# A change to a kernel

A Trainium2 kernel in raw Bass. Each change is traced through the code before it is run; then its result is given, and at the end why.

## The kernel

This version passes the check below. Parts that the changes do not touch are left out, as marked.

~~~python
from contextlib import ExitStack
import numpy as np
import concourse.bass as bass
from concourse import mybir
F32 = mybir.dt.float32
F32R = mybir.dt.float32r
BF16 = mybir.dt.bfloat16
U32 = mybir.dt.uint32
I32 = mybir.dt.int32
U8 = mybir.dt.uint8
ALU = mybir.AluOpType
ACT = mybir.ActivationFunctionType
AX = mybir.AxisListType
P = 128
B, S, D = 4, 1024, 256
NCTX, DCTX = 77, 192
H, DH = 4, 64
PR = H // 2
TPB = S // P
QT = 4
QW = QT * P
NKT = TPB + 1
NCP = NCTX + 1
NK = S + NCP
VW = DH + 1
VP = 3 * DH
NSC = 3
E, TOPK, G, TG, CAP = 64, 8, 8, 4, 256
EG = E // G
I = 128
ROUTE_SCALE = 2.5
NTOK = B * S
DUMP = CAP
ROW = D + 1 + E
LN_EPS = 1e-5
RMS_EPS = 1e-8
BIG = 1e30
MAGIC = 0x5F3759DF
SIDE = 3
RING = 8
PLANES = 3
JOIN_PARTS = 4
W_FREE = (16, 22, 39)
W_BUFS = W_FREE[-1]
NPR = 3
KEY_PAIRS = (NKT + 1) // 2
NORMED = {(B - 1, 0): ((0, 2), (2, 4)), (B - 1, 1): ((0, 2), (2, 3), (3, 4))}
CHOSEN = {(B - 1, 0): ((0, 2), (2, 4))}
BY_QUERIES = ((B - 1, 1),)
def key_order(b):
    return (0, 1, 2, 3, 4, 5, 6, 7, TPB) if b == 0 else (4, 5, 6, 7, 0, 1, 2, 3, TPB)
COST = {"z": {"act": 0.6}, "ln_turn": {"pe": 0.25, "act": 0.95}, "qk": {"pe": 1.75, "act": 1.2},
# ... lines 53 to 63 left out
SCORES, VALUES, COPIES = {"pe": 0.95, "act": 1.2}, {"pe": 1.75}, {"act": 2.4}
SLOT = 2.4
STATS_PIECES = 9
CHOICE = ("gates", "group_sums", "groups", "mask_groups", "bar_groups", "best", "replace", "chosen",
          "count", "pos", "slots", "slot_ids", "weights", "scale_weights")
CHOICE_TIME = {"gates": 0.9, "group_sums": 2.2, "groups": 0.85, "mask_groups": 1.4, "bar_groups": 0.45,
               "best": 0.75, "replace": 1.2, "chosen": 0.45, "count": 0.9, "pos": 0.9, "slots": 1.4, "slot_ids": 0.4,
               "weights": 1.2, "scale_weights": 0.65}
ENGINES = ("pe", "act", "dve", "pool", "sp")
UNITS = {"ln_turn": (1, "act"), "qk": (1, "act"), "v": (1, "act"), "q_turn": (1, "act"), "k_turn": (1, "act"),
         "max": (2, "dve"), "max_ctx": (2, "dve"), "qb": (2, "act"), "proj": (1, "dve"), "hn_turn": (1, "act"),
         "logits": (1, "act"), "pos": (1, "dve")}
PATIENCE = 0.3
FILLS = 5
HALF_SCATTERS = 16 * QT * TOPK
PHASE = 2 * NKT * PR
KEY_PACE = 4
ROOM = 1
LAST_MAXIMA = ((0, 12), (17, 29), (33, 50))
LAST_ROUTES = ((0, 0, 37), (0, 2, 43), (1, 0, 56))
ROUTE_PACE = 6
START = -60
class Plan:
# ... lines 87 to 89 left out
        order = [(b, x, pr) for b in range(B) for x in range(2) for pr in range(PR)]
# ... lines 91 to 144 left out
    def fill(self, g, cost):
        for e, c in cost.items():
            at = g
            while c > 0:
                have = self.load.get((e, at), 0.0)
                part = min(c, max(SLOT - have, 0.0))
                self.load[(e, at)] = have + part
                c -= part
                at += 1
    def put(self, t, first, after=(), room=ROOM):
        first = max([first, self.newest.get(t[0], first)] + [self.at[k] + hop for k, hop in after])
        cost = COST[t[0]]
        def over(g):
            return max([0.0] + [self.load.get((e, g), 0.0) + c - SLOT for e, c in cost.items()])
        g = min(range(first, first + room + 1), key=over)
        self.slots.setdefault(g, []).append(t)
        for e, c in cost.items():
            self.load[(e, g)] = self.load.get((e, g), 0.0) + c
        self.at[t] = self.newest[t[0]] = g
        return g
    def chain(self, tasks, first, after=(), pace=0):
        for n, t in enumerate(tasks):
            self.put(t, first + int(pace * n), after)
            after = [(t, 0 if n + 1 < len(tasks) and set(COST[tasks[n + 1][0]]) == set(COST[t[0]]) else 1)]
        return after
    def scales(self, blk, first):
        self.chain([("scale", *blk, q) for q in range(2)], first + 1, pace=2)
    def stats(self, b, first):
        self.put(("x_next", b), first, [(("z", b - 1, TPB), 1)])
        self.chain([("stats", b, n) for n in range(STATS_PIECES)], first, [(("x_next", b), 4)])
# ... lines 175 to 207 left out
        after = [(("neg", *self.last_blk), 1)] if first > 0 else []
# ... lines 209 to 215 left out
    def route(self, half, first):
# ... lines 217 to 226 left out
        pace = 1.0 if half < (B - 2, 1) and x else 0.5
        for n in range(QT * TOPK):
            self.last_scatter = first + int(pace * n)
            self.slots.setdefault(self.last_scatter, []).append(("scat", b, x, n // TOPK, n % TOPK))
    def add(self, kind, *args):
        if kind == "scores":
            self.steps.append(args)
            if args[3] == 0:
                self.blocks.append(args[:3])
        self.tasks.append((kind, *args))
    def row_tasks(self, b, x, q0, q1):
        out = [("proj", b, x, t) for t in range(q0, q1)]
        out += [("hn_scale", b, x, n, q0, q1) for n in range(4)]
        out += [("hn", b, x, t) for t in range(q0, q1)]
        for t in range(q0, q1):
            out.append(("hn_turn", b, x, t))
            if t > q0:
                out.append(("logits", b, x, t - 1))
        return out + [("logits", b, x, q1 - 1)]
    def choice_tasks(self, b, x, q0, q1):
        return [(kind, b, x, q0, q1) for kind in CHOICE] + [("scat", b, x, q, k) for q in range(q0, q1)
                                                             for k in range(TOPK)]
    def route_tasks(self, b, x):
        out = [t for tiles in NORMED.get((b, x), ((0, QT),)) for t in self.row_tasks(b, x, *tiles)]
        last = out.index(("hn", b, x, QT - 1))
        out[last + 1:last + 1] = [("store", b, x), ("residual", b, 1) if x == 0 else ("residual", b + 1, 0)]
        for part in CHOSEN.get((b, x), ((0, QT),)):
            out += [(kind, b, x, *part) for kind in CHOICE]
        return out
    def normed_with(self, b, x, q):
        return next(k for k in NORMED.get((b, x), ((0, QT),)) if k[0] <= q < k[1])
    def needs(self, t):
        kind = t[0]
        def made(b, j, each=NKT, of=1):
            return each * b + key_order(b).index(j) // of
        def tile_at(at):
            return at // NKT, key_order(at // NKT)[at % NKT]
        if kind in ("z", "ln_turn", "qk", "v", "q_turn", "k_turn"):
            b, j = t[1:]
            at, pair = made(b, j), made(b, j, KEY_PAIRS, 2)
            two_before = tile_at(at - 2) if at >= 2 else None
            mine = key_order(b).index(j) // 2
        if kind == "z":
# ... lines 270 to 373 left out
        elif kind == "hn":
            b, x, q = t[1:]
            yield "act", 0.42, [("hn_scale", b, x, 3, *self.normed_with(b, x, q), "dve")] + (
                [("scat", b - 1, x, QT - 1, TOPK - 1, "pool", 3.5)] if b else [])
        elif kind == "hn_turn":
            n = self.rank[t]
# ... lines 380 to 386 left out
        elif kind in CHOICE:
# ... lines 388 to 398 left out
            if kind == "slot_ids" and b and not q0:
                done.append(("scat", b - 1, x, QT - 1, TOPK - 1, "pool", 3.5))
            yield "dve", CHOICE_TIME[kind] * (0.36 + 0.16 * (q1 - q0)), done
        elif kind == "scat":
# ... lines 403 to 443 left out
    def behind(self, t, e):
        if t == ("residual", 0, 0) and e == "pool":
            return [("qb", 0, 0, 0, "act")]
        if t == ("stats", 1, 0):
            return [("neg", 0, 0, 0, "dve")]
        if e == "pe" and t[0] == "max" and t[1:4] == (0, 0, 0) and t[5] == 0:
            return [("ln_turn", 0, TPB, "pe")]
        if e == "pe" and t[0] in ("max", "max_ctx") and t[1:4] == (0, 0, 1):
            return [("qb", 0, 0, 0, "pe")]
        return []
    def paced(self, b, x, q, k):
        if (b, x) < (B - 2, 0):
            return NKT * PR * (2 * b + x + 2) + (TOPK * q + k) // 2
    def normed(self, at):
        b, pair = at // KEY_PAIRS, at % KEY_PAIRS
        return ("norm_q" if pair < KEY_PAIRS - 1 else "norm", b, pair, "pool")
    def schedule(self):
# ... lines 461 to 482 left out
        self.order = {e: [] for e in ENGINES}
        banks = [None] * SIDE
        filled = 0
        self.units = []
        def ready(e, n, t, time, done):
            at = free[e]
            for k in done:
# ... lines 490 to 492 left out
                if k not in end:
                    return None
                at = max(at, end[k] + late)
            if e == "pe" and t[0] in UNITS:
                for i in range(UNITS[t[0]][0]):
                    last = banks[(filled + i) % SIDE]
                    if last:
                        if last not in end:
                            return None
                        at = max(at, end[last] + 0.06)
            return at
        best = {}
        while any(queues[e] for e in ENGINES):
            for e in ENGINES:
                if e in best:
                    continue
                can = [(ready(e, *k[-1]), k[-1]) for k in queues[e].values()]
                can = [k for k in can if k[0] is not None]
                if can:
                    soon = min(k[0] for k in can)
                    best[e] = min((k for k in can if k[0] <= soon + PATIENCE), key=lambda k: k[1][0])
            e = min(best, key=lambda k: best[k][0])
            at, (n, t, time, done) = best[e]
            queues[e][t[0]].pop()
            if not queues[e][t[0]]:
                del queues[e][t[0]]
            free[e] = end[(*t, e)] = at + time
            self.order[e].append(t)
            if e == "pe" and t[0] in UNITS:
                count, by = UNITS[t[0]]
                for i in range(count):
                    banks[filled % SIDE] = (*t, by)
                    filled += 1
                self.units += [t] if count == 1 else [(*t, i) for i in range(count)]
            best = {}
        self.end = end
def build(nc, a, out):
    with ExitStack() as ctx:
        def sem(name):
            return ctx.enter_context(nc.semaphore(name))
        slot_rows = nc.dram_tensor("slot_rows", [E * CAP, ROW], F32).ap()
        sums = [nc.dram_tensor(f"sum{n}", [NTOK + DUMP, D], F32).ap() for n in range(1, PLANES)]
        names = ["x_loaded", "ctx_loaded", "wqkv_in", "wkvx_in", "qk_g_in", "misc_in", "mask_loaded", "mask_made", "ctx_masked",
                 "const_made", "empty_made", "pads_made", "filled", "vec_step", "pool_step", "stats_done", "z_made", "unit_full",
                 "emptied_act", "emptied_vec", "squares_summed", "rs_made", "normed", "hi_made", "lo_made", "ql_made",
                 "kb_copied0", "kb_copied1", "neg_made", "scores_full", "probs_made", "values_done",
                 "o_copied", "o_scaled", "xres_loaded", "xres_based", "x2_stored", "hn_scaled", "hn_made", "sel_made",
                 "slots_made", "rows_made", "scattered0", "scattered1",
                 *[f"w_early{n}" for n in range(3)], *[f"w_loaded{n}" for n in range(W_BUFS)],
                 *[f"x_in{n}" for n in range(RING)], "rows_turned", "turned_copied", "gate_up", "silu_made", "h_made",
                 "y_full", "y_made", *[f"added{n}" for n in range(PLANES)], *[f"sums{n}_in" for n in range(JOIN_PARTS)],
                 *[f"out{n}_in" for n in range(JOIN_PARTS)], "summed", "stored_out"]
        program(nc, a, out, slot_rows, sums, {n: sem(n) for n in names}, ctx)
def rsqrt(v, link, x, shifted, y, t, pieces=range(4)):
    if 0 in pieces:
        link(v.tensor_scalar(shifted, x.bitcast(U32), 1, None, ALU.logical_shift_right))
        link(v.tensor_scalar(y.bitcast(I32), shifted, -1.0, float(MAGIC), ALU.mult, ALU.add))
    for n in pieces:
        if n > 0:
            link(v.scalar_tensor_tensor(t, y, -0.5, y, ALU.mult, ALU.mult))
            link(v.tensor_tensor(t, t, x, ALU.mult))
            link(v.scalar_tensor_tensor(y, t, 1.5, y, ALU.add, ALU.mult))
def layernorm_stats(v, link, s, m, b, piece):
    eps_v, scale, scale2, half, shifted = (m[n] for n in ("st_v", "ln_s", "st_r", "st_t", "st_i"))
    mean, var = m["mv"][:, :, 0], m["mv"][:, :, 1]
    lat = slice(0, TPB)
    if piece < 3:
# ... lines 560 to 572 left out
    elif piece == 4:
        link(v.tensor_scalar(eps_v[:], var, LN_EPS, None, ALU.add))
        rsqrt(v, link, eps_v[:], shifted[:], scale[:], half[:], (0, 1))
    elif piece == 5:
        rsqrt(v, link, eps_v[:], shifted[:], scale[:], half[:], (2, 3))
    elif piece == 6:
        link(v.tensor_tensor(eps_v[:, lat], scale[:, lat], scale[:, lat], ALU.mult))
        link(v.tensor_tensor(eps_v[:, lat], eps_v[:, lat], var[:, lat], ALU.mult))
        link(v.tensor_scalar(eps_v[:, lat], eps_v[:, lat], LN_EPS, None, ALU.add))
        rsqrt(v, link, eps_v[:, lat], shifted[:, lat], scale2[:, lat], half[:, lat], (0,))
    elif piece == 7:
        rsqrt(v, link, eps_v[:, lat], shifted[:, lat], scale2[:, lat], half[:, lat], (1, 2))
    else:
        rsqrt(v, link, eps_v[:, lat], shifted[:, lat], scale2[:, lat], half[:, lat], (3,))
        link(v.tensor_tensor(scale[:, lat], scale[:, lat], scale2[:, lat], ALU.mult))
        v.scalar_tensor_tensor(m["ln_nb"][:], mean, -1.0, scale[:], ALU.mult, ALU.mult).then_inc(s["stats_done"], 1)
def program(nc, a, out, slot_rows, sums, s, ctx):
    def sb(name, shape, dt=F32):
        return ctx.enter_context(nc.sbuf_tensor(name, shape, dt))
    with ExitStack() as first:
        def sb_first(name, shape, dt=F32):
            return first.enter_context(nc.sbuf_tensor(name, shape, dt))
        pool_mem = sb_first("pool", [P, PR * NKT * VP + TPB * D + 4 * 2 * D])
        K = [sb_first("K0", [P, H, NK], F32R), sb_first("K1", [P, H, NK], F32R)]
# ... lines 597 to 602 left out
        xres = sb_first("xres", [P, QT, D])
        sq = sb_first("sq", [P, 2, 2 * H, DH])
        st = sb_first("st", [P, 2, 2, H, 2 * DH], F32R)
        Kb = sb_first("Kb", [VW, H, NK], F32R)
        qbT = [sb_first("qbT0", [VW, 2, QW], F32R), sb_first("qbT1", [VW, 2, QW], F32R)]
        wqkv = sb_first("wqkv_s", [P, 2, 3 * D])
        wkvx = sb_first("wkvx_s", [DCTX // 2, 2, 2 * D])
        rows = [sb_first("rows0", [P, QT, ROW]), sb_first("rows1", [P, QT, ROW])]
        reused = (pool_mem, *K, Q0, *Q1, QL0, *QL1, V1, probs, oT, xres, sq, st, Kb, *qbT, wqkv, wkvx, *rows)
        sizes = [int(np.prod(k.shape[1:])) for k in reused]
    (pool_2, K0_2, K1_2, Q0_2, Q1a_2, Q1b_2, QL0_2, QL1a_2, QL1b_2, V1_2, probs_2, oT_2, xres_2, sq_2, st_2,
     Kb_2, qbT0_2, qbT1_2, wqkv_2, wkvx_2, rows0_2, rows1_2) = (
        sb(f"again{n}", [P, size]) for n, size in enumerate(sizes))
    wo = sb("wo_s", [P, PR, D])
    gate = sb("gate_s", [P, 2, E])
    gate_bias = sb("gate_bias_s", [P, E])
    bo = sb("bo_s", [P, D])
    ln_g, ln_b = sb("ln_g_s", [P, 2]), sb("ln_b_s", [P, 2])
    lx_g, lx_b = sb("lx_g_s", [DCTX // 2, 2]), sb("lx_b_s", [DCTX // 2, 2])
    qk_g = sb("qk_g_s", [P, 2 * DH])
    gam = sb("gam", [P, H, DH])
    ident = sb("ident", [P, P])
    tri = sb("tri", [P, P], BF16)
    ones = sb("ones_b", [P, P], BF16)
    slot_base = sb("slot_base", [P, E])
    token_id = sb("token_id", [P, TPB])
    x_at, raw_at = PR * NKT * VP, PR * NKT * VP + TPB * D
    V = [pool_mem[:, 0:x_at].rearrange("p (g t d) -> p g t d", g=PR, t=NKT), V1[:]]
    den = sb("den", [P, QW])
    xin = pool_mem[:, x_at:raw_at].rearrange("p (t d) -> p t d", t=TPB)
    xctx = sb("xctx", [NCTX, DCTX])
    mask_u8 = sb("mask_u8", [NCTX, B], U8)
    mask_bias = sb("mask_bias", [NCTX, B])
    kept, masked = sb("kept", [P, B, NCP], U8), sb("masked", [P, B, NCP], U8)
    ctx_first = sb("ctx_first", [P, H, NCP])
    bn = sb("bn", [P, NKT, 6])
    mv = sb("mv", [P, NKT, 2])
    st_v, st_t, st_r = (sb(n, [P, NKT]) for n in ("st_v", "st_t", "st_r"))
    st_i = sb("st_i", [P, NKT], U32)
    ln_s, ln_nb = sb("ln_s", [P, NKT]), sb("ln_nb", [P, NKT])
    z = sb("z", [P, 2, D])
    lnT = sb("lnT", [P, 2, 2, P])
    raw = pool_mem[:, raw_at:].rearrange("p (s c a h d) -> p s c a h d", s=2, c=2, a=2, h=H)
    rs_v, rs_y, rs_t = (sb(n, [P, 2, 2, 2, H]) for n in ("rs_v", "rs_y", "rs_t"))
    rs_i = sb("rs_i", [P, 2, 2, 2, H], U32)
    mp = sb("mp", [P, 2, QT, 3])
    mx = sb("mx", [P, 2, QT])
    bnC, mvC = sb("bnC", [P, QT, 6]), sb("mvC", [P, QT, 2])
    c_v, c_y, c_t, c_nb = (sb(n, [P, QT]) for n in ("c_v", "c_y", "c_t", "c_nb"))
    c_i = sb("c_i", [P, QT], U32)
    hnT = sb("hnT", [P, 2, 2, P])
    sc, sfc, rep, sel, wsel = (sb(n, [P, QT, E]) for n in ("sc", "sfc", "rep", "sel", "wsel"))
    th, key = sb("th", [P, QT, E]), wsel
# ... lines 656 to 658 left out
    gs, pen = (sb(n, [P, QT, G]) for n in ("gs", "pen"))
    gm8, v8, k8, adj = (sb(n, [P, QT, 8]) for n in ("gm8", "v8", "k8", "adj"))
    g4, gr = sb("g4", [P, QT, 8]), sb("gr", [P, QT, 8])
    selb = sb("selb", [P, QT, E], BF16)
    carry = sb("carry", [P, QT + 1, E], BF16)
    wden = sb("wden", [P, QT])
    slot_idx = [sb("slot_idx0", [P, QT, 8], U32), sb("slot_idx1", [P, QT, 8], U32)]
    ps_s = ctx.enter_context(nc.psum_tensor("ps_s", [P, NSC, QW], F32))
    ps_o = ctx.enter_context(nc.psum_tensor("ps_o", [P, 2, QW], F32))
    ps_u = ctx.enter_context(nc.psum_tensor("ps_u", [P, SIDE, 512], F32))
    m = locals()
    def parts(t, count, size):
        return [t[:, size * n:size * (n + 1)] for n in range(count)]
    w_at = parts(pool_2, 8, 3 * D) + parts(K0_2, 5, 3 * D) + parts(Q1a_2, 2, 3 * D) + parts(QL1a_2, 1, 3 * D)
    w_at += parts(Q0_2, 2, 3 * D) + parts(QL0_2, 1, 3 * D) + parts(sq_2, 1, 3 * D) + parts(st_2, 2, 3 * D)
    w_at += parts(K1_2, 5, 3 * D) + parts(Kb_2, 5, 3 * D) + parts(probs_2, 4, 3 * D) + parts(Q1b_2, 2, 3 * D)
    w_at += parts(qbT1_2, 1, 3 * D)
    xr = parts(wqkv_2, 2, 2 * ROW) + parts(wkvx_2, 1, 2 * ROW) + parts(rows0_2, 2, 2 * ROW)
    xr += parts(rows1_2, 2, 2 * ROW) + parts(qbT0_2, 1, 2 * ROW)
    xr = [k.rearrange("p (t r) -> p t r", t=2) for k in xr]
    y_out = [k.rearrange("p (t d) -> p t d", t=2) for k in parts(V1_2, 6, 2 * D) + parts(oT_2, 2, 2 * D)]
    xT = [k.rearrange("p (c q) -> p c q", c=2) for k in parts(QL1b_2, 2, 2 * CAP)]
    silu, hid = parts(xres_2, 4, CAP)[0:2], parts(xres_2, 4, CAP)[2:4]
    size = NTOK // P // JOIN_PARTS * D
    sum_at = [parts(K1_2, 2, size) + parts(Q0_2, 1, size) + parts(Q1a_2, 1, size),
              parts(pool_2, 3, size) + parts(Kb_2, 1, size), parts(K0_2, 2, size) + parts(Kb_2, 2, size)[1:]
              + parts(Q1b_2, 1, size)]
    row_ids = sb("row_ids", [P, RING, 2], U32)
    ps_x, ps_g, ps_y = (k.rearrange("p b (t q) -> p b t q", t=2) for k in (ps_s[:, 0:2], ps_u[:, 0:2], ps_o[:, 0:2]))
    slots_dram = slot_rows.rearrange("(e p t) r -> e p t r", p=P, t=2)
    plan = Plan()
    units, steps, blocks = plan.units, plan.steps, plan.blocks
    unit_no = {u: i for i, u in enumerate(units)}
    step_no = {u: i for i, u in enumerate(steps)}
    block_no = {u: i for i, u in enumerate(blocks)}
    logit_units = [u for u in units if u[0] == "logits"]
    turn_units = [u for u in units if u[0] == "hn_turn"]
    pos_units = [u for u in units if u[0] == "pos"]
    scaled_no = {(t[4], *t[1:3]): n for n, t in enumerate(t for t in plan.tasks if t[0] == "hn_scale" and t[3] == 3)}
    part_no = {(*u[1:3], q): n for n, u in enumerate(pos_units) for q in range(u[3], u[4])}
    def owner(u):
        return "vec" if UNITS[u[0]][1] == "dve" else "act"
    emptied = [0] * len(units)
    for e in ("act", "dve"):
        n = 0
        for t in plan.order[e]:
            if t[0] in UNITS and UNITS[t[0]][1] == e:
                for u in [t] if UNITS[t[0]][0] == 1 else [(*t, i) for i in range(2)]:
                    n += 1
                    emptied[unit_no[u]] = n
    def bank(u):
        return ps_u[:, unit_no[u] % SIDE, :]
    def wait_full(eng, u):
        eng.wait_ge(s["unit_full"], unit_no[u] + 1)
    def wait_empty(eng, u):
        eng.wait_ge(s["emptied_" + owner(u)], emptied[unit_no[u]])
    def wait_block(eng, blk):
        eng.wait_ge(s["values_done"], NKT * (block_no[blk] + 1))
    def rows_of(j):
        return P if j < TPB else NCTX
    def queries(b, x):
        return (Q0, QL0) if x == 0 else (Q1[b % 2], QL1[b % 2])
    quarters = st[:].rearrange("p c a (g e) d -> p (c a g) (e d)", e=2).rearrange("p k (f d) -> p k f d", f=4)
    def of_block(b, x, n, k):
        return (k // 2, 2 * n + k % 2) if (b, x) in BY_QUERIES else (n, k)
    def raw_pairs(at):
        return raw[:, at % 2].rearrange("p c a (g e) d -> p (c a g) e d", e=2)
    def made(b, j, each=NKT, of=1):
        return each * b + key_order(b).index(j) // of
    def of_tiles(pair):
        return slice(0, 4 * PR) if pair < KEY_PAIRS - 1 else slice(2 * PR, 3 * PR)
    def ql_count(at):
        return (KEY_PAIRS - 1) * (at // KEY_PAIRS) + min(at % KEY_PAIRS + 1, KEY_PAIRS - 1)
    def keys_of(pair):
        return slice(2 * PR, of_tiles(pair).stop)
    def norms(r, at, pair):
        flat = r[:, at % 2].rearrange("p c a h -> p (c a h)")
        return flat if pair < KEY_PAIRS - 1 else flat[:, 2 * H:3 * H]
    x_dram = a["x"].rearrange("(b t p) d -> b p t d", b=B, p=P)
    out_dram = out[0:NTOK, :].rearrange("(b t p) d -> b p t d", b=B, p=P)
    empty = rows[0][:, 0:2, :]
    with ExitStack() as inner, nc.Block() as block:
        inner.enter_context(nc.allow_non_contiguous_dma(reason="small constants"))
        @block.sync
        def _(sp):
            def fill_slots(half):
                mine = slice(half * E // 2, (half + 1) * E // 2)
                sp.dma_start(slot_rows.rearrange("(e p t) r -> p e (t r)", p=P, t=2)[:, mine, :],
                             empty.rearrange("p t r -> p (t r)").unsqueeze(1).to_broadcast([P, E // 2, 2 * ROW])
                             ).then_inc(s["filled"], 16)
            def copy_kb(b, pr):
                for h in range(2 * pr, 2 * pr + 2):
                    high = slice(0, DH) if h % 2 == 0 else slice(DH, 2 * DH)
                    sp.dma_start(Kb[0:DH, h, 0:NK].bitcast(F32), K[b % 2][high, h, :].bitcast(F32)
                                 ).then_inc(s[f"kb_copied{pr}"], 16)
            sp.dma_start(xin, x_dram[0]).then_inc(s["x_loaded"], 16)
            sp.dma_start(xctx[:], a["ctx"][0]).then_inc(s["ctx_loaded"], 16)
            for dst, src in ((ln_g, a["ln_g"]), (ln_b, a["ln_b"]), (wqkv, a["wqkv"])):
                sp.dma_start(dst[:], src).then_inc(s["wqkv_in"], 16)
            sp.dma_start(qk_g[:], a["qk_g"].to_broadcast([P, 2 * DH])).then_inc(s["qk_g_in"], 16)
            for dst, src in ((lx_g, a["lx_g"]), (lx_b, a["lx_b"]), (wkvx, a["wkvx"])):
                sp.dma_start(dst[:], src).then_inc(s["wkvx_in"], 16)
            sp.dma_start(mask_u8[:], a["mask_col"].rearrange("b n o -> n (b o)")).then_inc(s["mask_loaded"], 16)
            sp.dma_start(kept[:, :, 0:NCTX], a["mask_row"].rearrange("b o n -> o b n").to_broadcast([P, B, NCTX])
                         ).then_inc(s["mask_loaded"], 16)
            sp.dma_start(bo[:], a["bo"].to_broadcast([P, D])).then_inc(s["misc_in"], 16)
            sp.dma_start(gate_bias[:], a["gate_bias"].to_broadcast([P, E])).then_inc(s["misc_in"], 16)
            sp.dma_start(wo[:], a["wo"]).then_inc(s["misc_in"], 16)
            sp.dma_start(gate[:], a["gate"]).then_inc(s["misc_in"], 16)
            sp.wait_ge(s["empty_made"], 1)
            fill_slots(0)
            for t in plan.order["sp"]:
                kind = t[0]
                if kind == "kv_done":
# ... lines 773 to 778 left out
                    if b == 0:
                        copy_kb(0, 1)
                        fill_slots(1)
                        sp.dma_start(out[NTOK:NTOK + DUMP, :].rearrange("(p t) d -> p t d", t=2),
                                     rows[1][:, 0:2, 0:D]).then_inc(s["filled"], 16)
                        for plane in sums:
                            sp.dma_start(plane.rearrange("(p t) d -> p t d", p=P),
                                         rows[1][:, 0:1, 0:D].to_broadcast([P, (NTOK + DUMP) // P, D])
                                         ).then_inc(s["filled"], 16)
                elif kind == "o_copy" and t[2:] == (1, 1):
# ... lines 789 to 822 left out
            def load_rows(e):
                sp.dma_start(xr[e % RING], slots_dram[e]).then_inc(s[f"x_in{e % RING}"], 16)
            for x in range(2):
                sp.wait_ge(s[f"scattered{x}"], B * HALF_SCATTERS)
            sp.wait_ge(s["x2_stored"], 16 * 2 * B)
            for e in range(RING):
# ... lines 829 to 846 left out
        @block.gpsimd
        def _(pool):
            n_pool = 0
            def link(ins):
                nonlocal n_pool
                n_pool += 1
                ins.then_inc(s["pool_step"], 1)
                pool.wait_ge(s["pool_step"], n_pool)
            link(pool.memset(ident[:], 0.0))
            pool.affine_select(out=ident[:], in_=ident[:], compare_op=ALU.not_equal, fill=1.0, base=0,
                               pattern=[[-1, P]], channel_multiplier=1).then_inc(s["const_made"], 1)
            pool.memset(rows[1][:], 0.0)
            link(pool.memset(empty, 0.0))
            pool.iota(empty[:, :, D:D + 1], pattern=[[P, 2], [0, 1]], base=NTOK, channel_multiplier=1,
                      allow_small_or_imprecise_dtypes=True).then_inc(s["empty_made"], 1)
            pool.wait_ge(s["empty_made"], 1)
            link(pool.memset(Kb[DH:VW, :, :].bitcast(F32), 1.0))
            link(pool.memset(K[1][:, :, NK - 1:NK].bitcast(F32), 0.0))
            pool.memset(K[0][:, :, NK - 1:NK].bitcast(F32), 0.0).then_inc(s["pads_made"], 1)
            for v_ in V:
                pool.memset(v_[:, :, :, DH:2 * DH], 1.0).then_inc(s["pads_made"], 1)
            link(pool.memset(ones[:], 1.0))
            pool.affine_select(out=tri[:], in_=ones[:], compare_op=ALU.is_gt, fill=0.0, base=0, pattern=[[1, P]],
                               channel_multiplier=-1)
            pool.iota(slot_base[:], pattern=[[CAP, E]], base=1, channel_multiplier=0,
                      allow_small_or_imprecise_dtypes=True)
            pool.iota(token_id[:], pattern=[[P, TPB]], base=0, channel_multiplier=1,
                      allow_small_or_imprecise_dtypes=True).then_inc(s["const_made"], 1)
            def scatter(b, x, q, k):
                n = part_no[(b, x, q)]
                if k == 0:
                    pool.wait_ge(s["slots_made"], n + 1)
                    pool.wait_ge(s["rows_made"], n + 1)
                    pool.wait_ge(s["hn_made"], QT * (2 * b + x) + q + 1)
                    pool.wait_ge(s["filled"], 16 * FILLS)
                if plan.paced(b, x, q, k) and k % 2 == 0:
                    pool.wait_ge(s["values_done"], plan.paced(b, x, q, k) + 1)
                pool.indirect_dma_start(
                    out=slot_rows, out_offset=bass.IndirectOffsetOnAxis(ap=slot_idx[x][:, q, k:k + 1], axis=0),
                    in_=rows[x][:, q, :], in_offset=None, bounds_check=E * CAP - 1,
                    oob_is_err=False).then_inc(s[f"scattered{x}"], 16)
            for t in plan.order["pool"]:
                kind = t[0]
                if kind == "norm":
                    b, pair = t[1:]
                    at = KEY_PAIRS * b + pair
                    rows_ = raw[:, at % 2].rearrange("p c a h d -> p (c a h) d")
                    if pair == KEY_PAIRS - 1:
                        rows_ = rows_[:, 2 * H:3 * H, :]
                    y = norms(rs_y, at, pair)
                    pool.wait_ge(s["rs_made"], at + 1)
                    i = pool.tensor_tensor(rows_, rows_, y.unsqueeze(2).to_broadcast([P, y.shape[1], DH]), ALU.mult)
                    if pair == KEY_PAIRS - 1:
                        i.then_inc(s["normed"], 1)
                    else:
                        link(i)
                elif kind == "norm_q":
                    b, pair = t[1:]
                    at = KEY_PAIRS * b + pair
                    mine = raw[:, at % 2, 0].rearrange("p a h d -> p a (h d)")
                    if at == 0:
                        pool.wait_ge(s["pads_made"], 2)
                    pool.tensor_tensor(mine, mine, gam[:].rearrange("p h d -> p (h d)").unsqueeze(1).to_broadcast(
                        [P, 2, H * DH]), ALU.mult).then_inc(s["normed"], 1)
                elif kind == "lo":
                    b, pair = t[1:]
                    at = KEY_PAIRS * b + pair
# ... lines 914 to 942 left out
            for e in range(E):
# ... lines 944 to 946 left out
                for t in range(2):
                    pool.indirect_dma_start(
                        out=(out, *sums)[e % PLANES],
                        out_offset=bass.IndirectOffsetOnAxis(ap=row_ids[:, e % RING, t:t + 1], axis=0),
                        in_=y_out[e % RING][:, t, :], in_offset=None, bounds_check=NTOK + DUMP - 1, oob_is_err=True,
                        compute_op=ALU.add).then_inc(s[f"added{e % PLANES}"], 16)
        @block.tensor
        def _(pe):
            def free_bank(u):
                if unit_no[u] >= SIDE:
                    wait_empty(pe, units[unit_no[u] - SIDE])
            pe.wait_ge(s["const_made"], 1)
            for t in plan.order["pe"]:
# ... lines 960 to 1002 left out
                elif kind == "max":
# ... lines 1004 to 1008 left out
                    for i in range(2):
                        free_bank((*t, i))
                        pe.matmul(bank((*t, i))[:, :], queries(b, x)[0][:, 2 * pr + i, tile * P:(tile + 1) * P],
                                  K[b % 2][:, 2 * pr + i, half * 512:(half + 1) * 512], start=True, stop=True
                                  ).then_inc(s["unit_full"], 1)
                elif kind == "max_ctx":
# ... lines 1015 to 1019 left out
                    for k in range(QT):
                        pr, tile = of_block(b, x, n, k)
                        for i in range(2):
                            part = slice(DH * i, DH * (i + 1))
                            ins = pe.matmul(bank((*t, i))[:, k * NCP:(k + 1) * NCP],
                                            queries(b, x)[0][part, 2 * pr + i, tile * P:(tile + 1) * P],
                                            K[b % 2][part, 2 * pr + i, S:NK], start=(k == 0), stop=(k == QT - 1),
                                            skip_group_check=True)
                            if k == QT - 1:
                                ins.then_inc(s["unit_full"], 1)
# ... lines 1030 to 1040 left out
                elif kind == "scores":
# ... lines 1042 to 1050 left out
                    for hh in range(2):
# ... lines 1052 to 1055 left out
                        if (b, x) in BY_QUERIES:
                            for e in range(2):
                                h, mine = 2 * hh + e, slice(2 * P * e, 2 * P * (e + 1))
                                pe.matmul(dst[:, mine], K[b % 2][:, h, kt * P:kt * P + rk],
                                          queries(b, x)[0][:, h, 2 * P * pr:2 * P * (pr + 1)], start=(e == 0),
                                          stop=False, skip_group_check=True)
                                i = pe.matmul(dst[:, mine], Kb[:, h, kt * P:kt * P + rk],
                                              qbT[block_no[(b, x, pr)] % 2][:, hh, mine], start=False, stop=(e == 1),
                                              skip_group_check=True)
                            i.then_inc(s["scores_full"], 1)
                            continue
                        pe.matmul(dst, K[b % 2][:, h, kt * P:kt * P + rk], queries(b, x)[0][:, h, :], start=True,
                                  stop=False)
                        pe.matmul(dst, Kb[:, h, kt * P:kt * P + rk], qbT[block_no[(b, x, pr)] % 2][:, hh, :],
                                  start=False, stop=True).then_inc(s["scores_full"], 1)
                elif kind == "values":
                    b, x, pr, kt = t[1:]
# ... lines 1073 to 1079 left out
                    for hh in range(2):
                        pe.wait_ge(s["probs_made"], 2 * n + hh + 1)
                        if (b, x) in BY_QUERIES:
                            for e in range(2):
                                mine = slice(2 * P * e, 2 * P * (e + 1))
                                i = pe.matmul(ps_o[:, e, 2 * P * hh:2 * P * (hh + 1)],
                                              V[b % 2][0:rk, hh, kt, DH * e:DH * e + P], probs[0:rk, n % NPR, hh, mine],
                                              start=(kt == 0 and hh == 0), stop=(kt == NKT - 1 and hh == 1),
                                              skip_group_check=True)
                            continue
                        i = pe.matmul(ps_o[:, hh, :], V[b % 2][0:rk, pr, kt, DH * hh:DH * hh + P],
# ... lines 1091 to 1104 left out
                elif kind == "hn_turn":
                    b, x, tile = t[1:]
                    pe.wait_ge(s["hn_made"], QT * (2 * b + x) + tile + 1)
                    for c in range(2):
                        i = pe.transpose(bank(t)[:, c * P:(c + 1) * P], rows[x][:, tile, c * P:(c + 1) * P], ident[:])
                    i.then_inc(s["unit_full"], 1)
                elif kind == "logits":
# ... lines 1112 to 1117 left out
                elif kind == "pos":
# ... lines 1119 to 1123 left out
                    for tile in range(first, end):
                        dst = bank(t)[:, tile * E:(tile + 1) * E]
                        pe.matmul(dst, tri[:], selb[:, tile, :], start=(tile == first), stop=False,
                                  skip_group_check=True)
                        i = pe.matmul(dst, ones[:], carry[:, tile, :], start=False, stop=(tile == end - 1),
                                      skip_group_check=True)
                    i.then_inc(s["unit_full"], 1)
            def turn(e):
                pe.wait_ge(s[f"x_in{e % RING}"], 16 * (e // RING + 1))
                if e >= 2:
                    pe.wait_ge(s["turned_copied"], e - 1)
                for k in range(2):
                    for t in range(2):
                        i = pe.transpose(ps_x[:, e % 2, k, t * P:(t + 1) * P], xr[e % RING][:, t, k * P:(k + 1) * P],
                                         ident[:])
                i.then_inc(s["rows_turned"], 1)
# ... lines 1140 to 1154 left out
            def down(e):
                pe.wait_ge(s["h_made"], e + 1)
                if e >= 2:
                    pe.wait_ge(s["y_made"], e - 1)
                for t in range(2):
                    i = pe.matmul(ps_y[:, e % 2, t, :], hid[e % 2][:, t * P:(t + 1) * P],
                                  w_at[e % W_BUFS][:, 4 * I:4 * I + D], start=True, stop=True)
                i.then_inc(s["y_full"], 1)
            turn(0)
# ... lines 1164 to 1172 left out
        def _(act):
            for t in plan.order["act"]:
# ... lines 1175 to 1295 left out
                elif kind == "hn":
# ... lines 1297 to 1299 left out
                    if tile == 0:
                        if b == 0:
                            act.wait_ge(s["filled"], 16 * FILLS)
                        else:
                            act.wait_ge(s[f"scattered{x}"], HALF_SCATTERS * b)
                    act.activation(rows[x][:, tile, 0:D], xres[:, tile, :], ACT.Identity,
                                   scale=c_y[:, tile:tile + 1], bias=c_nb[:, tile:tile + 1]).then_inc(s["hn_made"], 1)
                elif kind == "hn_turn":
# ... lines 1308 to 1318 left out
            def copy(e):
                act.wait_ge(s["rows_turned"], e + 1)
                if e >= 2:
                    act.wait_ge(s["gate_up"], e - 1)
                act.activation(xT[e % 2], ps_x[:, e % 2, :, :], ACT.Copy).then_inc(s["turned_copied"], 1)
            def gate_of(e):
                act.wait_ge(s["gate_up"], e + 1)
                if e >= 2:
                    act.wait_ge(s["h_made"], e - 1)
                act.activation(silu[e % 2], ps_g[:, e % 2, 0, :], ACT.Silu).then_inc(s["silu_made"], 1)
# ... lines 1329 to 1336 left out
        def _(v):
            n_vec = 0
            def link(ins):
                nonlocal n_vec
                n_vec += 1
                ins.then_inc(s["vec_step"], 1)
                v.wait_ge(s["vec_step"], n_vec)
# ... lines 1344 to 1349 left out
            for h in range(H):
                i = v.scalar_tensor_tensor(gam[:, h, :], qk_g[:, 0:DH], DH ** -0.5, qk_g[:, DH:2 * DH], ALU.mult,
                                           ALU.mult)
            i.then_inc(s["pads_made"], 1)
            v.wait_ge(s["mask_loaded"], 32)
            v.tensor_scalar(mask_bias[:], mask_u8[:], BIG, -BIG, ALU.mult, ALU.add)
            link(v.memset(kept[:, :, NCTX:NCP], 0))
            v.tensor_scalar(masked[:], kept[:], 0.0, None, ALU.is_equal).then_inc(s["mask_made"], 1)
            n_part = 0
            for t in plan.order["dve"]:
# ... lines 1360 to 1378 left out
                elif kind == "rs":
# ... lines 1380 to 1382 left out
                    if piece == 0:
                        v.wait_ge(s["squares_summed"], NKT * b + min(2 * pair + 2, NKT))
                        if at >= 2:
                            v.wait_ge(s["normed"], at - 1)
                        link(v.tensor_scalar(r, r, 1.0 / DH, RMS_EPS ** 2, ALU.mult, ALU.max))
                    rsqrt(v, link, r, shifted, y, half, (piece,))
                    if piece == 3:
# ... lines 1390 to 1396 left out
                elif kind == "mask_ctx":
# ... lines 1398 to 1405 left out
                    link(v.tensor_tensor(ctx_first[:], first_key.to_broadcast(by_head),
                                         masked[:, b, :].unsqueeze(1).to_broadcast(by_head), ALU.mult))
                    link(v.tensor_tensor(ctx_keys, ctx_keys.bitcast(F32), kept[:, b, :].unsqueeze(1).to_broadcast(by_head),
                                         ALU.mult))
                    v.tensor_tensor(ctx_keys, ctx_keys.bitcast(F32), ctx_first[:], ALU.add).then_inc(s["ctx_masked"], 1)
                elif kind == "max_ctx":
# ... lines 1412 to 1415 left out
                elif kind == "neg":
# ... lines 1417 to 1420 left out
                    if (b, x) in BY_QUERIES:
                        i = v.tensor_scalar(queries(b, x)[1][:, :, 2 * pr:2 * pr + 2, DH].rearrange(
                            "p (g i) t -> p g i t", i=2), mx[:].rearrange("p i (g t) -> p g i t", g=PR), -1.0, None, ALU.mult)
                    else:
                        i = v.tensor_scalar(queries(b, x)[1][:, 2 * pr:2 * pr + 2, :, DH:VW], mx[:].unsqueeze(3), -1.0,
                                            None, ALU.mult)
                    i.then_inc(s["neg_made"], 1)
                elif kind == "scale":
# ... lines 1429 to 1437 left out
                    link(v.reciprocal(sums_, sums_))
                    v.tensor_tensor(out_, out_, sums_, ALU.mult).then_inc(s["o_scaled"], 1)
                elif kind == "proj":
                    b, x, tile = t[1:]
# ... lines 1442 to 1447 left out
                elif kind == "hn_scale":
                    b, x, piece, q0, q1 = t[1:]
                    mine = slice(q0, q1)
                    if piece == 0:
                        if 2 * b + x and q0 == 0:
                            v.wait_ge(s["hn_made"], QT * (2 * b + x))
                        link(v.tensor_scalar(c_v[:, mine], mvC[:, mine, 1], LN_EPS, None, ALU.add))
                    rsqrt(v, link, c_v[:, mine], c_i[:, mine], c_y[:, mine], c_t[:, mine], (piece,))
                    if piece == 3:
                        v.scalar_tensor_tensor(c_nb[:, mine], mvC[:, mine, 0], -1.0, c_y[:, mine], ALU.mult, ALU.mult
                                               ).then_inc(s["hn_scaled"], 1)
                elif kind == "gates":
                    n_part += 1
                    wait_empty(v, ("logits", b, x, tiles.stop - 1))
                    link(v.tensor_scalar(sc_, th[:, tiles, :], 1.0, 0.5, ALU.add, ALU.mult))
                    link(v.tensor_tensor(sfc_, sc_, gate_bias[:].unsqueeze(1).to_broadcast([P, n_tiles, E]), ALU.add))
                elif kind == "group_sums":
# ... lines 1465 to 1483 left out
                elif kind == "mask_groups":
# ... lines 1485 to 1488 left out
                    link(v.tensor_tensor(pen[:, tiles, :], gr[:, tiles, :], gs[:, tiles, :], ALU.not_equal))
                    link(v.tensor_scalar(pen[:, tiles, :], pen[:, tiles, :], 2 * BIG, -BIG, ALU.mult, ALU.add))
                elif kind == "bar_groups":
                    by_group = sfc_.rearrange("p q (g e) -> p q g e", g=G)
# ... lines 1493 to 1503 left out
                    link(v.tensor_tensor(selb[:, tiles, :], rep_, sfc_, ALU.not_equal))
                elif kind == "count":
                    for q in range(*t[3:]):
                        i = v.tensor_tensor(carry[:, q + 1, :], carry[:, q, :], selb[:, q, :], ALU.add)
                        if q < tiles.stop - 1:
                            link(i)
                    i.then_inc(s["sel_made"], 1)
                elif kind == "pos":
                    if n_part == 1:
                        v.wait_ge(s["const_made"], 2)
                    pos = bank(t).rearrange("p (q e) -> p q e", e=E)[:, tiles, :]
                    link(v.tensor_tensor(key_, pos, slot_base[:].unsqueeze(1).to_broadcast([P, n_tiles, E]), ALU.add))
                    v.scalar_tensor_tensor(rep_, pos, float(CAP), selb[:, tiles, :], ALU.is_lt, ALU.mult
                                           ).then_inc(s["emptied_vec"], 1)
                elif kind == "slots":
                    wait_empty(v, ("pos", *t[1:]))
                    v.wait_ge(s["sel_made"], n_part)
                    if tiles.stop == QT:
                        link(v.tensor_copy(carry[:, 0, :], carry[:, QT, :]))
                    link(v.tensor_tensor(key_, key_, rep_, ALU.mult))
                    for q in range(*t[3:]):
                        i = v.max(k8[:, q, :], key[:, q, :])
                    link(i)
                elif kind == "slot_ids":
                    if b and tiles.start == 0:
                        v.wait_ge(s[f"scattered{x}"], HALF_SCATTERS * b)
                    link(v.tensor_scalar(adj[:, tiles, :], k8[:, tiles, :], 0.0, 1e6, ALU.is_equal, ALU.mult))
                    v.scalar_tensor_tensor(slot_idx[x][:, tiles, :], k8[:, tiles, :], -1.0, adj[:, tiles, :], ALU.add,
                                           ALU.add).then_inc(s["slots_made"], 1)
                elif kind == "weights":
                    link(v.tensor_tensor(wsel_, sc_, selb[:, tiles, :], ALU.mult))
                    link(v.tensor_reduce(wden_, wsel_, AX.X, ALU.add))
                    link(v.tensor_scalar(wden_, wden_, 1e-20, None, ALU.add))
                    link(v.reciprocal(wden_, wden_))
                elif kind == "scale_weights":
                    link(v.scalar_tensor_tensor(rows[x][:, tiles, D + 1:ROW], wsel_, ROUTE_SCALE,
                                                wden_.unsqueeze(2).to_broadcast([P, n_tiles, E]), ALU.mult, ALU.mult))
                    ids = slice(QT * x + tiles.start, QT * x + tiles.stop)
                    v.tensor_copy(rows[x][:, tiles, D:D + 1], token_id[:, ids].unsqueeze(2)).then_inc(s["rows_made"], 1)
                    if x == 1 and tiles.stop == QT:
                        v.wait_ge(s["rows_made"], n_part)
                        link(v.tensor_scalar(token_id[:], token_id[:], float(S), None, ALU.add))
            def hidden(e):
                v.wait_ge(s["silu_made"], e + 1)
                if e >= 2:
                    v.wait_ge(s["y_full"], e - 1)
                v.tensor_tensor(hid[e % 2], silu[e % 2], ps_g[:, e % 2, 1, :], ALU.mult).then_inc(s["h_made"], 1)
            def weigh(e):
                r = e % RING
                v.wait_ge(s["y_full"], e + 1)
                if e >= RING:
                    v.wait_ge(s[f"added{(e - RING) % PLANES}"], 32 * ((e - RING) // PLANES + 1))
                for t in range(2):
                    v.tensor_scalar(y_out[r][:, t, :], ps_y[:, e % 2, t, :], xr[r][:, t, D + 1 + e:D + 2 + e], None, ALU.mult)
                v.tensor_copy(row_ids[:, r, :].unsqueeze(2), xr[r][:, :, D:D + 1]).then_inc(s["y_made"], 1)
            hidden(0)
# ... lines 1560 to 1570 left out
def kernel(x, ctx_768, mask_BxS2_bk0, L0_xattn_ln_x_g, L0_xattn_ln_x_b, L0_xattn_ln_l_g, L0_xattn_ln_l_b,
# ... lines 1572 to 1574 left out
    from concourse.bass_utils import run_bass_kernel_spmd
    def chunks(wt, rows):
        return wt.reshape(-1, rows, wt.shape[-1]).transpose(1, 0, 2)
    arr = np.asarray
    mask = arr(mask_BxS2_bk0)
# ... lines 1580 to 1598 left out
    }
    nc = bacc.Bacc("TRN2", target_bir_lowering=False, num_devices=1, dynamic_dma_scratch_size=4096)
    arrays, aps = {}, {}
    for name, value in data.items():
        arrays[f"in_{name}"] = np.ascontiguousarray(value)
        aps[name] = nc.dram_tensor(f"in_{name}", value.shape, mybir.dt.from_np(value.dtype),
                                   kind="ExternalInput").ap()
    out = nc.dram_tensor("out_rows", (NTOK + DUMP, D), F32, kind="ExternalOutput").ap()
    build(nc, aps, out)
# ... lines 1608 to 1610 left out
~~~

## The check

Each version is built for the chip and then run in the instruction-level simulator with its race detector on. The run must end, and the outputs must be finite and agree with the reference within bounds. A version can fail by a data race, a semaphore race, a deadlock, NaN or inf, wrong values, a read of memory that it has not written, or a refusal by the build. The simulator fills memory that was never written with NaN and refuses most reads of bytes that still belong to an earlier tile.

## Change 1, to the kernel above

~~~diff
--- before.py
+++ after.py
@@ -530,7 +530,7 @@
     with ExitStack() as ctx:
         def sem(name):
             return ctx.enter_context(nc.semaphore(name))
-        slot_rows = nc.dram_tensor("slot_rows", [E * CAP, ROW], F32).ap()
+        slot_rows = nc.dram_tensor("slot_rows", [E * CAP + 2 * QT * TOPK * P, ROW], F32).ap()
         sums = [nc.dram_tensor(f"sum{n}", [NTOK + DUMP, D], F32).ap() for n in range(1, PLANES)]
         names = ["x_loaded", "ctx_loaded", "wqkv_in", "wkvx_in", "qk_g_in", "misc_in", "mask_loaded", "mask_made", "ctx_masked",
                  "const_made", "empty_made", "pads_made", "filled", "vec_step", "pool_step", "stats_done", "z_made", "unit_full",
@@ -626,6 +626,7 @@
     ones = sb("ones_b", [P, P], BF16)
     slot_base = sb("slot_base", [P, E])
     token_id = sb("token_id", [P, TPB])
+    spare_row = sb("spare_row", [P, 2, QT, TOPK])
     x_at, raw_at = PR * NKT * VP, PR * NKT * VP + TPB * D
     V = [pool_mem[:, 0:x_at].rearrange("p (g t d) -> p g t d", g=PR, t=NKT), V1[:]]
     den = sb("den", [P, QW])
@@ -685,7 +686,7 @@
               + parts(Q1b_2, 1, size)]
     row_ids = sb("row_ids", [P, RING, 2], U32)
     ps_x, ps_g, ps_y = (k.rearrange("p b (t q) -> p b t q", t=2) for k in (ps_s[:, 0:2], ps_u[:, 0:2], ps_o[:, 0:2]))
-    slots_dram = slot_rows.rearrange("(e p t) r -> e p t r", p=P, t=2)
+    slots_dram = slot_rows[0:E * CAP, :].rearrange("(e p t) r -> e p t r", p=P, t=2)
     plan = Plan()
     units, steps, blocks = plan.units, plan.steps, plan.blocks
     unit_no = {u: i for i, u in enumerate(units)}
@@ -743,7 +744,7 @@
         def _(sp):
             def fill_slots(half):
                 mine = slice(half * E // 2, (half + 1) * E // 2)
-                sp.dma_start(slot_rows.rearrange("(e p t) r -> p e (t r)", p=P, t=2)[:, mine, :],
+                sp.dma_start(slot_rows[0:E * CAP, :].rearrange("(e p t) r -> p e (t r)", p=P, t=2)[:, mine, :],
                              empty.rearrange("p t r -> p (t r)").unsqueeze(1).to_broadcast([P, E // 2, 2 * ROW])
                              ).then_inc(s["filled"], 16)
             def copy_kb(b, pr):
@@ -870,6 +871,9 @@
                                channel_multiplier=-1)
             pool.iota(slot_base[:], pattern=[[CAP, E]], base=1, channel_multiplier=0,
                       allow_small_or_imprecise_dtypes=True)
+            pool.iota(spare_row[:].rearrange("p x q k -> p (x q k)"), pattern=[[P, 2 * QT * TOPK]], base=E * CAP + 1,
+                      channel_multiplier=1,
+                      allow_small_or_imprecise_dtypes=True)
             pool.iota(token_id[:], pattern=[[P, TPB]], base=0, channel_multiplier=1,
                       allow_small_or_imprecise_dtypes=True).then_inc(s["const_made"], 1)
             def scatter(b, x, q, k):
@@ -883,8 +887,7 @@
                     pool.wait_ge(s["values_done"], plan.paced(b, x, q, k) + 1)
                 pool.indirect_dma_start(
                     out=slot_rows, out_offset=bass.IndirectOffsetOnAxis(ap=slot_idx[x][:, q, k:k + 1], axis=0),
-                    in_=rows[x][:, q, :], in_offset=None, bounds_check=E * CAP - 1,
-                    oob_is_err=False).then_inc(s[f"scattered{x}"], 16)
+                    in_=rows[x][:, q, :], in_offset=None).then_inc(s[f"scattered{x}"], 16)
             for t in plan.order["pool"]:
                 kind = t[0]
                 if kind == "norm":
@@ -1527,7 +1530,8 @@
                 elif kind == "slot_ids":
                     if b and tiles.start == 0:
                         v.wait_ge(s[f"scattered{x}"], HALF_SCATTERS * b)
-                    link(v.tensor_scalar(adj[:, tiles, :], k8[:, tiles, :], 0.0, 1e6, ALU.is_equal, ALU.mult))
+                    link(v.tensor_scalar(adj[:, tiles, :], k8[:, tiles, :], 0.0, None, ALU.is_equal))
+                    link(v.tensor_tensor(adj[:, tiles, :], adj[:, tiles, :], spare_row[:, x, tiles, :], ALU.mult))
                     v.scalar_tensor_tensor(slot_idx[x][:, tiles, :], k8[:, tiles, :], -1.0, adj[:, tiles, :], ALU.add,
                                            ALU.add).then_inc(s["slots_made"], 1)
                 elif kind == "weights":
~~~

### Trace

1. The hunks in order.
 - `slot_rows` grows from `E * CAP` to `E * CAP + 2 * QT * TOPK * P` rows of 321 floats.
 - A new SBUF tensor `spare_row` of shape [128, 2, 4, 8] fp32 appears.
 - `slots_dram` and `fill_slots` now view `slot_rows[0:E * CAP, :]`.
 - A Pool `iota` fills `spare_row`, between the iotas of `slot_base` and `token_id`.
 - `scatter` loses `bounds_check` and `oob_is_err=False`; its increment of `scattered{x}` stays.
 - `slot_ids` on Vector computes a 0/1 flag in `adj`, multiplies it by `spare_row[:, x, tiles, :]`, and then forms the index as before.

2. DRAM ranges. E * CAP = 64 * 256 = 16384. The addition is 2 * 4 * 8 * 128 = 8192, so there are 24576 rows, 0 to 24575. `slots_dram` splits 16384 rows as e = 64, p = 128, t = 2, which is exact. `fill_slots(0)` covers e 0..31 and `fill_slots(1)` covers 32..63, both with the old shapes. Without the slice the rearrange would have given e = 96, and the two half fills would still have taken only the first 64. The expert loads reach rows 0..16383 only.

3. Are the unfilled rows 16384..24575 ever read? The printed consumer is `sp.dma_start(xr[e % RING], slots_dram[e])`, with e below 64. The scatter only writes, with no `compute_op`, so it does not read its destination. Nothing printed needs those rows to hold data.

4. Iota values. The view "p (x q k)" is contiguous with 64 elements, and the pattern is [[128, 64]], base 16385, partition multiplier 1. At p = 0, x = q = k = 0 the value is 16385. In the middle, x = 1, q = 0, k = 0 has linear number 32: 16385 + 4096 = 20481 at p = 0. The last, linear 63 at p = 127, is 16385 + 8064 + 127 = 24576. All are below 2^24, so they are exact in fp32. Output in SBUF from Pool is legal.

5. Index arithmetic. A kept entry has k8 = pos + slot_base in 1..16384: the flag is 0, adj is 0, and the index is k8 - 1. A dropped one has k8 = 0: the flag is 1, adj is `spare_row`, and the index is -1 + spare, from 16384 to 24575. The highest index equals the last row. With `bounds_check` gone, can any index leave the tensor? `rep_` is (pos < 256) times the selection, and `key_` is multiplied by it, so key is either 0 or at most 255 + 1 + 63 * 256 = 16384. Both cases stay inside.

6. Shapes. For tiles (0,4), `adj[:, tiles, :]` is [128, 4, 8], and so is `spare_row[:, x, tiles, :]`. For the (B-1, 0) parts (0,2) and (2,4), both are [128, 2, 8]. `tensor_scalar` with a None second scalar and one operation has the form already used for `masked`. Both inputs of the `tensor_tensor` are fp32 SBUF tensors starting at partition 0, so the different-quadrant hazard that the Trainium skill's VectorE page describes does not arise.

7. Is `spare_row` complete before Vector reads it? The iota has no increment of its own; the following `token_id` iota raises `const_made` to 2. The Trainium skill's GPSIMD page says that consecutive Pool instructions are no barrier between cores, but each core finishes its share of one before starting the next, and completion needs all eight cores. Thus completion of the `token_id` iota covers every core's share of the `spare_row` iota. On Vector, `pos` with n_part == 1 runs `v.wait_ge(s["const_made"], 2)`, and `pos` precedes `slot_ids` in CHOICE. The read is covered. `token_id` is later rewritten by Vector, while `spare_row` never is, so no write follows the reads.

8. The in-place chain. The flag write is linked: `vec_step` rises and Vector waits. The multiply is linked too, and then `scalar_tensor_tensor` reads `adj`. `n_vec` is counted as instructions are emitted, so one extra link shifts both sides equally. Does the next part overwrite `adj` before the previous final op read it? Many linked Vector ops lie between them: gates, group_sums, slots and so on. Vector is strict FIFO, and a later op's completion bounds the earlier read.

9. Two scatters to one spare row. Within one half of one batch, (q, k, p) are distinct, so 32 scatters of 128 rows hit 4096 distinct rows. Halves x = 0 and x = 1 use 16384..20479 and 20480..24575, disjoint. Thus no DMA repeats an index within itself, which the DMA page warns about. Formerly dropped entries wrote nothing, so this is new write traffic.

10. Across batches the same row returns: (b, x, q, k, p) and (b+1, x, q, k, p) may both drop. Two DMA writes on one queue are not ordered by that queue. Which wait separates them? `slot_ids` with b >= 1 and tiles.start == 0 waits for `scattered{x}` >= HALF_SCATTERS * b, where HALF_SCATTERS = 16 * 32 = 512. At b = 1 that is the full count of batch 0's half. Only afterwards can it raise `slots_made`, which `scatter` waits for as n + 1 at k == 0. At b = 3, x = 0, the second part follows the first on Vector, so the count 1536 covers it too. No increments of batch b of that half can fill the threshold early, since its scatters await this op.

11. Fill against scatter: rows of the kept range are still guarded by `filled` >= 16 * FILLS. Spare rows are not filled. Loads wait for `scattered{x}` at B * 512 = 2048, and every scatter still increments by 16, dropped rows included, so no count changes.

12. SBUF space. The visible `reused` block is about 195,456 bytes, taking Q as 2048 floats each, QL as 1040, probs 3072, oT 1024 and V1 3456; their declarations are left out, so these are inferred from uses. The remaining visible tensors come to about 27,580 bytes. The sum is near 223,036 against 229,376 - 4,096 = 225,280. The margin is about 2.2 KB before padding and the left-out lines 656 to 658. The growth is 2 * 4 * 8 * 4 = 256 bytes. This probably fits but cannot be closed exactly from the printed lines.

13. Engine order. `plan.order` comes from fixed cost tables and is unchanged; the extra Vector op changes real time only. Every cross-engine use in the changed path has a semaphore, and the change adds no cross-engine wait, so no cycle is added.

14. Weighing. The riskiest new access is the reuse of a spare row by a later batch, closed by `v.wait_ge(s[f"scattered{x}"], HALF_SCATTERS * b)`. Indices stay within 0..24575, and the constant is ready by `const_made` 2. The residual risk is SBUF space and the builder's handling of an indirect DMA without a bound. The forecast is that the version passes.

Verdict before the run: it passes the check (chance of passing: 88 in 100).

### Result

The version passed the check. It also gave the right result on a Trainium2 chip.

## Why change 1 passed

A near version failed with a data race:

~~~text
RaceCondition: Single-core race (core 0)
WRITE(slot_rows) without proper synchronization with prior op WRITE(slot_rows) that updates scattered1 to 256, but this WRITE only waited on scattered1 >= 0. Both are SDMA packets (numbered per (queue, engine) ring, over the whole run, in the order their producers registered them): prior is packet #47 on SWDGE queue 0 (qPoolDynamic) engine 8; current is packet #55 on SWDGE queue 0 (qPoolDynamic) engine 8: same ring (engine 8), but no packet from #47 up to (not including) #55 carries DMB or WB, and a bit on the later packet itself orders nothing before it. Remedy: DMB or WB on the earlier packe [cut]
[cut]
~~~

From that version to this one:

~~~diff
--- before.py
+++ after.py
@@ -531,5 +531,5 @@
         def sem(name):
             return ctx.enter_context(nc.semaphore(name))
-        slot_rows = nc.dram_tensor("slot_rows", [E * CAP + P, ROW], F32).ap()
+        slot_rows = nc.dram_tensor("slot_rows", [E * CAP + 2 * QT * TOPK * P, ROW], F32).ap()
         sums = [nc.dram_tensor(f"sum{n}", [NTOK + DUMP, D], F32).ap() for n in range(1, PLANES)]
         names = ["x_loaded", "ctx_loaded", "wqkv_in", "wkvx_in", "qk_g_in", "misc_in", "mask_loaded", "mask_made", "ctx_masked",
@@ -627,5 +627,5 @@
     slot_base = sb("slot_base", [P, E])
     token_id = sb("token_id", [P, TPB])
-    spare_row = sb("spare_row", [P, 1])
+    spare_row = sb("spare_row", [P, 2, QT, TOPK])
     x_at, raw_at = PR * NKT * VP, PR * NKT * VP + TPB * D
     V = [pool_mem[:, 0:x_at].rearrange("p (g t d) -> p g t d", g=PR, t=NKT), V1[:]]
@@ -872,5 +872,6 @@
             pool.iota(slot_base[:], pattern=[[CAP, E]], base=1, channel_multiplier=0,
                       allow_small_or_imprecise_dtypes=True)
-            pool.iota(spare_row[:], pattern=[[0, 1]], base=E * CAP + 1, channel_multiplier=1,
+            pool.iota(spare_row[:].rearrange("p x q k -> p (x q k)"), pattern=[[P, 2 * QT * TOPK]], base=E * CAP + 1,
+                      channel_multiplier=1,
                       allow_small_or_imprecise_dtypes=True)
             pool.iota(token_id[:], pattern=[[P, TPB]], base=0, channel_multiplier=1,
@@ -1530,5 +1531,6 @@
                     if b and tiles.start == 0:
                         v.wait_ge(s[f"scattered{x}"], HALF_SCATTERS * b)
-                    link(v.tensor_scalar(adj[:, tiles, :], k8[:, tiles, :], 0.0, spare_row[:], ALU.is_equal, ALU.mult))
+                    link(v.tensor_scalar(adj[:, tiles, :], k8[:, tiles, :], 0.0, None, ALU.is_equal))
+                    link(v.tensor_tensor(adj[:, tiles, :], adj[:, tiles, :], spare_row[:, x, tiles, :], ALU.mult))
                     v.scalar_tensor_tensor(slot_idx[x][:, tiles, :], k8[:, tiles, :], -1.0, adj[:, tiles, :], ALU.add,
                                            ALU.add).then_inc(s["slots_made"], 1)
~~~

The delicate place is the row number that a dropped choice receives. The old index (about 1e6) was beyond `bounds_check`, so nothing was written; now every dropped choice writes. The deciding rule is in the message and on the DMA skill page: two writes on one ring are not ordered, so scatters in flight together must hit distinct rows.

`pattern=[[P, 2 * QT * TOPK]]` with `channel_multiplier=1`, read as `spare_row[:, x, tiles, :]`, gives each (x, q, k, p) its own row. The range is 16384 to 24575, inside the 24576 rows.

The near version had `spare_row` as `[P, 1]` with `pattern=[[0, 1]]`. Any drop on partition p, from any scatter, went to row 16384 + p. The message shows two writes of `slot_rows`, the prior one bringing `scattered1` to 256, its 16th scatter, while the later waited on `scattered1 >= 0`. The exact pair is not named; likely it is two batch 0, x = 1 scatters with a drop on one partition.

Rows recur only in the next batch, where `v.wait_ge(s[f"scattered{x}"], HALF_SCATTERS * b)` precedes the index write, and `scatter` waits on `slots_made`.

The trace in hindsight. The forecast was right. Steps 9 and 10 decided it: 32 scatters of 128 rows fill 4096 distinct rows per half, and reuse waits for 512 * b. Step 5 keeps every index within 0 to 24575. Step 12 rested partly on inferred shapes and lines left out; its sums recount to 195,456 and 27,580 bytes, and the result settles that the 256 added bytes fit. It also settles the doubt about an indirect DMA built without a bound. Step 13 leaned on the partly left-out scheduler.

To carry over. When a scatter that skipped dropped entries is made to write them to spare rows, check that scatters in flight together never share a spare row, and that a completion wait stands before a row is used again.
